# Transformer layer with head attention, causal retention and top-two expert routing

A Trainium2 kernel in raw Bass, and a series of changes to it. Each change is traced through the code, then its result is given.

`run_steps` gives every engine the same software pipeline over items called duos: 16 unrolled steps, a `Fori` loop in groups of four, then trailing steps, with `at(lag)` naming the item that a stage handles in step `s`. A second pipeline over tiles runs the routed experts, and a third applies the last norm. During the unrolled steps the three expert weights are also loaded into `w_new`, measured, scaled and split into fp16 high and low halves, at step 0 and the steps listed in `MEASURE`, `SPLIT` and `FETCH`. The PSUM tensor `TR` holds `X2T`, `LG`, `RANK` and the 128 columns of `SPREAD` that carry a weight's per-partition maxima to all partitions. Explicit semaphores order the engines: a stage waits for its input's count and, itself or through an earlier wait of its engine, for the count that frees the slot it overwrites.

## The inputs

The reference program's inputs, by name, type and shape:

~~~text
x: float32 [128, 64, 128]
ctx_1024: float32 [128, 64, 128]
L0_attn_Wq: float32 [128, 128]
L0_attn_Wk: float32 [128, 128]
L0_attn_Wv: float32 [128, 128]
L0_attn_Wo: float32 [128, 128]
L0_attn_bo: float32 [128]
L0_ffn_gate: float32 [128, 8]
L0_ffn_experts_w1: float32 [8, 128, 512]
L0_ffn_experts_w2: float32 [8, 512, 128]
L0_ffn_experts_w3: float32 [8, 128, 512]
~~~

## The kernel

This version passes the check below. Parts that the changes do not touch are left out, as marked.

~~~python
from contextlib import ExitStack
import numpy as np
import concourse.bass as bass
from concourse import mybir
from concourse.alu_op_type import AluOpType as ALU
ACT = mybir.ActivationFunctionType
AX = mybir.AxisListType
F32 = mybir.dt.float32
F16 = mybir.dt.float16
BF16 = mybir.dt.bfloat16
I32 = mybir.dt.int32
U32 = mybir.dt.uint32
P = 128
S = 64
NH = 16
HD = 8
UNROLL = 4
RING = 4
TILE = 2 * P
ROW = P + 2
EPS = 1e-5
X_SCALE = 2.0 ** 8
W_SCALE = 2.0 ** 14
H_BOUND = 2.0 ** 15
TINY = 1e-15
# ... lines 26 to 63 left out
class Item:
    def __init__(self, eng, i, snaps, off):
        self.eng, self.i, self.snaps, self.off = eng, i, snaps, off
    def slot(self, n):
        return self.off % n
    def number(self, lo=0, hi=None):
        return self.off if self.i is None else self.i * UNROLL + self.off
# ... lines 71 to 88 left out
def wait(item, sem, back=0):
    if item.i is None and item.off + 1 - back <= 0:
        return
    item.eng.wait_ge(sem, item.count(back))
def wait_ahead(item, sem, ahead, n):
    if item.i is None:
        item.eng.wait_ge(sem, min(item.off + 1 + ahead, n))
    else:
        item.eng.wait_ge(sem, item.count(-ahead))
def wait_ring(item, sems, back=0, per=16):
    if item.i is None and item.off - back < 0:
        return
    item.eng.wait_ge(sems[(item.off - back) % RING], item.ring_count(per, back))
def run_steps(eng, n, first, lags, body):
    def alone(s):
        body(lambda lag: Item(eng, None, None, s - lag) if 0 <= s - lag < n else None)
    for s in range(first):
        alone(s)
    if n > first:
        with eng.Fori(0, (n - first) // UNROLL) as i:
            snaps = {}
            for k in range(UNROLL):
                body(lambda lag, k=k: Item(eng, i, snaps, first + k - lag))
    for s in range(n, n + lags):
        alone(s)
def build(nc, x, ctx, w_qkv, wo_by_token, bo, gate, w1, w3, w2, table, where, out):
# ... lines 115 to 120 left out
    A_FIRST = 16
    PE_LAGS, ACT_LAGS, DVE_LAGS, POOL_LAGS, SP_LAGS = 10, 9, 11, 13, 4
    NORM_GAP = 2
    B_FIRST, B_LAGS = 8, 3
    C_SLICES = 4
    n_chunks_c = n_tok // P // C_SLICES
    C_FIRST, C_LAGS = 8, 3
    assert (n_duo - A_FIRST) % UNROLL == 0 and (n_tiles - B_FIRST) % UNROLL == 0
    xs = nc.dram_tensor("routed_rows", [n_exp * (region + TILE), ROW], F32).ap()
    halves = nc.dram_tensor("token_halves", [2 * n_tok + 2 * n_exp * TILE, P], F32).ap()
# ... lines 131 to 136 left out
    with ExitStack() as stack:
        def sb(name, shape, dt=F32):
            return stack.enter_context(nc.sbuf_tensor(name, [P, *shape], dt))
        def ps(name, n):
            return stack.enter_context(nc.psum_tensor(name, [P, n], F32))
        def sem(name):
            return stack.enter_context(nc.semaphore(name))
        def ring_sem(name):
            return [sem(f"{name}{i}") for i in range(RING)]
        tab = sb("tab", [table.shape[1]])
        def const(name):
            a, b = where[name]
            return tab[:, a:b]
# ... lines 150 to 204 left out
        def zero_rows(ap):
            return ap[:, 0:2 * n_exp * ROW].rearrange("p (n c) -> p n c", c=ROW)
        spare_rows = zero_rows(prod_ev[:, :, :, :, :].rearrange("p u i d j -> p (u i d j)"))
        pad_rows = zero_rows(w_new)
        def in_new(at, c):
            return w_new[:, at * RING * 2:(at + c) * RING * 2].rearrange("p (r u c) -> p r u c", r=RING, u=2)
        xg, yw, xh = in_new(0, ROW), in_new(ROW, P), in_new(ROW + P, P)
        x_hl = k_t[:, 0:2, :, :].rearrange("p r u t -> p (r u t)").bitcast(F16).rearrange("p (s k t) -> p s k t", s=2, k=2)
# ... lines 213 to 223 left out
        XT, SC, YY, TR = ps("XT", 512), ps("SC", 512), ps("YY", 512), ps("TR", 512)
        QKV, ST = ps("QKV", 1024), ps("ST", 1024)
        qkv_ps = QKV[:, :].rearrange("p (u c) -> p u c", u=2)[:, :, 0:3 * P]
        XKT, QT, RET = XT[:, 0:2 * P], XT[:, 2 * P:4 * P], ST[:, 0:2 * P]
        YT, Y = YY[:, 0:2 * P], YY[:, 2 * P:4 * P]
        X2T, LG, RANK = TR[:, 0:2 * P], TR[:, 256:256 + 2 * n_exp], TR[:, 288:288 + 3 * n_exp]
        tab_in, small_in = sem("tab_in"), sem("small_in")
        abs_ready = sem("abs_ready")
        w_in = [sem(f"w_in{n}") for n in range(3)]
        max_ready, mats_ready, max_spread, top_ready, top_kept, inv_ready, scale_ready, hi_ready, lo_ready, exp_scales = (
            sem(n) for n in ("max_ready", "mats_ready", "max_spread", "top_ready", "top_kept", "inv_ready", "scale_ready",
                             "hi_ready", "lo_ready", "exp_scales"))
        consts_ready, pool_consts = sem("consts_ready"), sem("pool_consts")
        xt_done, qkv_done, x2t_done, logit_done, yt_done, y_done, rank_done = (
# ... lines 238 to 243 left out
        st_done, o_done, sm_ready = ([sem(f"{n}{u}") for u in range(2)] for n in ("st_done", "o_done", "sm_ready"))
        kt_ready, q8_ready = sem("kt_ready"), sem("q8_ready")
        xt_ready, qkv_ready, e_ready, og_ready, yt_ready, x2t_ready, ex_ready = (
            sem(n) for n in ("xt_ready", "qkv_ready", "e_ready", "og_ready", "yt_ready", "x2t_ready", "ex_ready"))
        qk_ready = [sem(f"qk_ready{u}") for u in range(2)]
        m_ready, den_ready, rden_ready, on_ready = (
            sem(n) for n in ("m_ready", "den_ready", "rden_ready", "on_ready"))
        lg_ready, mx_ready, ix_ready, oh_ready, ohs_ready, dlt_ready = (
            sem(n) for n in ("lg_ready", "mx_ready", "ix_ready", "oh_ready", "ohs_ready", "dlt_ready"))
        res2_ready, stat2_ready, mv2_ready, res1_ready, stat1_ready, mv1_ready = (
            sem(n) for n in ("res2_ready", "stat2_ready", "mv2_ready", "res1_ready", "stat1_ready", "mv1_ready"))
        nb_ready, x1_ready, x2_ready, dn_ready, w1_ready, w2_ready = (
            sem(n) for n in ("nb_ready", "x1_ready", "x2_ready", "dn_ready", "w1_ready", "w2_ready"))
        xqa_ready, xqb_ready, xq_ready = (sem(n) for n in ("xqa_ready", "xqb_ready", "xq_ready"))
        posf_ready, cnt_ready, posw_ready, pos_ready = (
            sem(n) for n in ("posf_ready", "cnt_ready", "posw_ready", "pos_ready"))
        xka_ready, xkb_ready, xk_ready, id_ready = (
            sem(n) for n in ("xka_ready", "xkb_ready", "xk_ready", "id_ready"))
# ... lines 262 to 279 left out
        def stand(it, n):
            wait(it, marked[n], 1)
            if n < 4:
                it.eng.memset(marks[:, n:n + 1], 0.0).then_inc(marked[n], 1)
            else:
                it.eng.tensor_tensor(marks[:, n:n + 1], half_c[:, 0:1], half_c[:, 0:1], ALU.add).then_inc(marked[n], 1)
        def absolute(n):
            return (w1_hl, w3_hl, w2_hl)[n][:, :, :].rearrange("p k i -> p (k i)").bitcast(F32)
        def norm_slot(c, d):
            return c.slot(2) if c else (d.off + NORM_GAP) % 2
        def wait_norms(c, d, sem, back=0):
            if c:
                wait(c, sem, back)
            else:
                wait(d, sem, back - NORM_GAP)
        def at_step(at, n):
            it = at(0)
            return it is not None and it.i is None and it.off == n
        MEASURE, SPLIT, FETCH = (2, 6, 9), (4, 8, 11), (5, 9)
        SPREAD = TR[:, 3 * P:4 * P]
        def swapped(ap):
            return couples(ap)[:, :, ::-1]
        def couples(ap):
            return ap.rearrange("p (e w) -> p e w", w=2)
        def twice(ap):
            return ap.unsqueeze(1).to_broadcast([P, 2, ap.shape[1]])
        block = stack.enter_context(nc.Block())
        @block.sync
        def _(eng):
            eng.dma_start(tab[:, :], table).then_inc(tab_in, 16)
            eng.dma_start(w_qkv_sb[:, :], w_qkv).then_inc(small_in, 16)
            eng.dma_start(wo_sb[:, :, :], wo_by_token).then_inc(small_in, 16)
            eng.dma_start(bo_sb[:, :], bo).then_inc(small_in, 16)
            eng.dma_start(gate_sb[:, :], gate).then_inc(small_in, 16)
            eng.wait_ge(pool_consts, 2)
            def step(at):
                if it := at(0):
                    wait(it, xt_done, RING)
                    eng.dma_start(x_sb[:, it.slot(RING), :, :], x_duos[it.number()]).then_inc(x_in[it.slot(RING)], 16)
                if it := at(3):
                    r = it.slot(RING)
                    wait(it, y_done, RING)
                    for u in range(2):
                        eng.dma_start(x_res[S * u:S * u + S, r, :, :], x_rows[it.number()][u]).then_inc(x_res_in[r], 16)
                if it := at(4):
                    r = it.slot(RING)
                    wait(it, xk_ready, RING)
                    eng.dma_start(ctx_sb[:, r, :, :], ctx_duos[it.number()]).then_inc(ctx_in[r], 16)
                    wait(it, o_done[1], RING)
                    for b in range(2):
                        eng.dma_start(ctx_bd[S * b:S * b + S, r, :, b, :], ctx_rows[it.number()][b]).then_inc(ctx_in[r], 16)
            run_steps(eng, n_duo, A_FIRST, SP_LAGS, step)
            eng.wait_ge(pads_ready, 1)
            eng.wait_ge(padi_ready, 1)
            for n in range(n_exp // 2):
                row = eng.value_load(pad_i[0:1, n:n + 1], min_val=n * region, max_val=n * region + n_tok)
                eng.dma_start(xs[bass.ds(row, TILE), :].rearrange("(u p) c -> p u c", p=P),
                              pad_rows[:, 2 * n:2 * n + 2, :]).then_inc(pads_out, 16)
            for r in range(RING):
                eng.wait_ge(routed_out[r], 64 * n_duo // RING)
            eng.wait_ge(pads_out, 16 * n_exp)
            eng.wait_ge(spare_out, 16)
            eng.wait_ge(lo_ready, 3)
            eng.wait_ge(table_ready, 1)
            def load_tile(at):
                if t := at(0):
                    row = eng.value_load(tile_base[0:1, bass.ds(t.number(), 1)], min_val=0, max_val=(n_exp - 1) * TILE + n_exp * region)
                    wait(t, xgt_done, RING)
                    wait(t, xh_ready, RING)
                    wait(t, wt_ready, RING)
                    wait(t, tok_ready, RING)
                    eng.dma_start(xg[:, t.slot(RING), :, :],
                                  xs[bass.ds(row, TILE), :].rearrange("(u p) c -> p u c", p=P)).then_inc(xg_in[t.slot(RING)], 16)
            run_steps(eng, n_tiles, B_FIRST, 0, load_tile)
            for r in range(RING):
                eng.wait_ge(half_out[r], 32 * n_tiles // RING)
            def last_norm(at):
                if c := at(0):
                    wait(c, fout_ready, RING)
                    eng.dma_start(fin[:, c.slot(RING), :, :, :],
                                  half_rows[:, bass.ds(c.number() * C_SLICES, C_SLICES), :, :]).then_inc(fin_in[c.slot(RING)], 16)
            run_steps(eng, n_chunks_c, C_FIRST, 0, last_norm)
        @block.tensor
        def _(eng):
            eng.wait_ge(tab_in, 16)
            eng.wait_ge(small_in, 16 * 4)
            eng.wait_ge(consts_ready, 1)
            def tokens_across(it):
                wait_ring(it, x_in)
                wait(it, q8_ready, 6)
                for u in range(2):
                    mm = eng.transpose(XKT[:, P * u:P * u + P], x_sb[:, it.slot(RING), u, :], ident)
                mm.then_inc(xt_done, 1)
            def project(it):
                wait(it, xt_ready)
                wait(it, qkv_ready, 1)
                wait(it, qk_ready[0], 1)
                wait(it, qk_ready[1], 1)
                for u in range(2):
                    mm = eng.matmul(qkv_ps[:, u, :], x_t[:, it.slot(2), u, :], w_qkv_sb[:, :], start=True, stop=True)
                mm.then_inc(qkv_done, 1)
            def scores(it, u):
                wait(it, qk_ready[u])
                wait(it, e_ready, 1)
                for n in range(HD):
                    mm = eng.matmul(SC[:, 256 * u:256 * u + 256], ident, prod_qk[:, u, n, :],
                                    start=(n == 0 and u == 0), stop=(n == HD - 1), skip_group_check=True)
                mm.then_inc(score_done[u], 1)
            def subtract_max(it):
                wait(it, m_ready)
                eng.matmul(SC[:, :].rearrange("p (i j) -> p i j", j=NH), minus,
                           m_sb[:, :, :].rearrange("p u i -> p (u i)").unsqueeze(2).to_broadcast([P, 2 * NH, NH]),
                           start=False, stop=True, skip_group_check=True).then_inc(sub_done, 1)
            def attention_out(it):
                wait(it, og_ready)
                wait(it, res1_ready, 1)
                for n in range(HD):
                    mm = eng.matmul(YT, wo_sb[:, n, :], o_g[:, :, n, :, :].rearrange("p u g h -> p u (g h)"),
                                    start=(n == 0), stop=(n == HD - 1))
                mm.then_inc(yt_done, 1)
            def residual(it):
                wait(it, yt_ready)
                wait_ring(it, x_res_in, per=32)
                for b in range(2):
                    eng.matmul(Y[:, P * b:P * b + P], y_t[:, b, :, :].rearrange("p u t -> p (u t)"), ident,
                               start=True, stop=False)
                    mm = eng.matmul(Y[:, P * b:P * b + P], ident, x_res[:, it.slot(RING), b, :], start=False, stop=True)
                mm.then_inc(y_done, 1)
            def keys_across(it):
                wait(it, xk_ready)
                wait_ahead(it, xt_ready, 4, n_duo)
                for u in range(2):
                    mm = eng.transpose(XKT[:, P * u:P * u + P], xk[:, u, :], ident)
                mm.then_inc(kt_done, 1)
            def queries_across(it):
                wait(it, xq_ready)
                wait_ahead(it, kt_ready, 1, n_duo)
                for b in range(2):
                    mm = eng.transpose(QT[:, P * b:P * b + P], xq[:, b, :], ident)
                mm.then_inc(qt_done, 1)
            def before_ret_scores(it, u):
                if u == 0:
                    wait(it, q8_ready)
                    wait(it, kt_ready)
                    wait(it, res2_ready, 1)
                else:
                    wait(it, sm_ready[0])
            def ret_scores(it, u):
                for b in range(2):
                    for half in range(2):
                        mm = eng.matmul(ST[S * b:S * b + S, 512 * half:512 * half + 512],
                                        k_t[S * half:S * half + S, it.slot(RING), u, S * b:S * b + S],
                                        q8[S * half:S * half + S, it.slot(2), b, u, :, :].rearrange("p r t -> p (r t)"),
                                        start=True, stop=True)
                mm.then_inc(st_done[u], 1)
            def ret_values(it, u):
# ... lines 436 to 439 left out
                for h in range(NH):
                    mm = eng.matmul(RET[S * u:S * u + S, :].rearrange("p (b c) -> p b c", b=2)[:, :, HD * h:HD * h + HD],
                                    sm[:, u, h, :], ctx_bd[:, it.slot(RING), u, :, HD * h:HD * h + HD],
                                    start=True, stop=True)
                mm.then_inc(o_done[u], 1)
            def rows_across(it):
                wait(it, x2_ready)
                wait(it, lg_ready, 1)
                wait(it, cnt_ready, 2)
                for u in range(2):
                    mm = eng.transpose(X2T[:, P * u:P * u + P], xe[:, it.slot(RING), u, 0, 0:P], ident)
                mm.then_inc(x2t_done, 1)
            def gates(it):
                wait(it, x2t_ready)
                for u in range(2):
                    mm = eng.matmul(LG[:, n_exp * u:n_exp * u + n_exp], x2_t[:, it.slot(2), u, :], gate_sb[:, :],
                                    start=True, stop=True)
                mm.then_inc(logit_done, 1)
            def ranks(it):
                wait(it, ohs_ready)
                wait(it, cnt_ready, 1)
                wait_ahead(it, lg_ready, 1, n_duo)
                o = ohs[:, it.slot(2), :, :]
                eng.matmul(RANK[:, 0:2 * n_exp], before_bf[:, :], o.rearrange("p u e -> p (u e)"),
                           start=True, stop=False, skip_group_check=True)
                eng.matmul(RANK[:, n_exp:2 * n_exp], ones_bf[:, :], o[:, 0, :], start=False, stop=True,
                           skip_group_check=True)
                for u in range(2):
                    mm = eng.matmul(RANK[:, 2 * n_exp:3 * n_exp], ones_bf[:, :], o[:, u, :],
                                    start=(u == 0), stop=(u == 1), skip_group_check=True)
                mm.then_inc(rank_done, 1)
            def spread_max(at):
                for n in range(3):
                    if at_step(at, SPLIT[n]):
                        eng.wait_ge(mats_ready, n + 1)
                        if it := at(8):
                            wait(it, x2t_ready, 1)
                        if it := at(9):
                            wait(it, lg_ready, 1)
                        if it := at(10):
                            wait(it, cnt_ready, 1)
                        eng.matmul(SPREAD, w_mats[:, :], ident, start=True, stop=True).then_inc(max_spread, 1)
                        eng.wait_ge(top_ready, n + 1)
            def step(at):
                spread_max(at)
                if it := at(5):
                    keys_across(it)
                if it := at(9):
                    gates(it)
                if it := at(7):
                    before_ret_scores(it, 1)
                if it := at(2):
                    scores(it, 1)
                if it := at(7):
                    ret_scores(it, 1)
                if it := at(5):
                    residual(it)
                if it := at(10):
                    ranks(it)
                if it := at(2):
                    subtract_max(it)
                if it := at(7):
                    ret_values(it, 0)
                if it := at(6):
                    queries_across(it)
                if it := at(7):
                    ret_values(it, 1)
                if it := at(4):
                    attention_out(it)
                if it := at(6):
                    before_ret_scores(it, 0)
                if it := at(0):
                    tokens_across(it)
                if it := at(6):
                    ret_scores(it, 0)
                if it := at(8):
                    rows_across(it)
                if it := at(1):
                    scores(it, 0)
                if it := at(0):
                    project(it)
            run_steps(eng, n_duo, A_FIRST, PE_LAGS, step)
            eng.wait_ge(lo_ready, 3)
            eng.wait_ge(hi_ready, 3)
            eng.wait_ge(table_ready, 1)
            eng.wait_ge(pos_ready, n_duo)
            eng.wait_ge(res1_ready, n_duo)
            eng.wait_ge(q8_ready, n_duo)
            eng.wait_ge(res2_ready, n_duo)
            XGT, YB = [TR, YY], [XT, SC]
            def hidden_product(out, w_hl, no, x, half):
                for n in range(2):
                    for k, (wp, xp) in enumerate(((0, 0), (0, 1), (1, 0))):
                        mm = eng.matmul(out[:, 512 * half + TILE * n:512 * half + TILE * (n + 1)],
                                        w_hl[:, wp, bass.ds(no * inner + P * (2 * half + n), P)], x_hl[:, x, xp, :],
                                        start=(k == 0), stop=(k == 2))
                return mm
            def tile_step(at):
                t, up, down = at(0), at(1), at(3)
                if up and down:
                    both = eng.value_load(two_exp[0:1, bass.ds(up.number(), 1)], min_val=0, max_val=n_exp * n_exp - 1)
                    up_no, down_no = eng.snap(both // n_exp), eng.snap(both % n_exp)
# ... lines 542 to 544 left out
                if t:
                    wait_ring(t, xg_in)
                    wait(t, xlo_ready, 2)
                    for u in range(2):
                        mm = eng.transpose(XGT[t.slot(2)][:, P * u:P * u + P], xg[:, t.slot(RING), u, 0:P], ident)
                    mm.then_inc(xgt_done, 1)
                if down:
# ... lines 552 to 554 left out
                    for u in range(2):
                        for n in range(n_chunk):
                            cols = bass.ds(down_no * inner + P * n, P)
                            for k, (h, wp) in enumerate(((hid_hi, 0), (hid_lo, 0), (hid_hi, 1))):
                                mm = eng.matmul(YB[down.slot(2)][:, P * u:P * u + P],
                                                h[:, down.slot(2), TILE * n + P * u:TILE * n + P * u + P], w2_hl[:, wp, cols],
                                                start=(n == 0 and k == 0), stop=(n == n_chunk - 1 and k == 2))
                    mm.then_inc(down_done, 1)
                if up:
                    wait(up, xhi_ready)
                    wait(up, xlo_ready)
                    for half in range(2):
                        wait(up, sil_ready[half], 1)
                        hidden_product(QKV, w1_hl, up_no, up.slot(2), half).then_inc(g_done[half], 1)
                        wait(up, hid_ready[half], 1)
                        hidden_product(ST, w3_hl, up_no, up.slot(2), half).then_inc(u_done[half], 1)
            run_steps(eng, n_tiles, B_FIRST, B_LAGS, tile_step)
        @block.scalar
        def _(eng):
            w2_parts = w2.rearrange("e (n p) h -> n p e h", p=P)
            def load_weights(n):
                if n > 0:
                    eng.wait_ge(lo_ready, n)
                if n < 2:
                    eng.dma_start(w_new[:, :].rearrange("p (e i) -> p e i", e=n_exp),
                                  (w1, w3)[n].rearrange("e h i -> h e i")).then_inc(w_in[n], 16)
                else:
                    for k in range(n_chunk):
                        eng.dma_start(w_new[:, :].rearrange("p (e n h) -> p e n h", e=n_exp, n=n_chunk)[:, :, k, :],
                                      w2_parts[k]).then_inc(w_in[n], 16)
            eng.wait_ge(tab_in, 16)
            eng.wait_ge(small_in, 16 * 4)
            def weights(at):
                if at_step(at, 0):
                    load_weights(0)
                    eng.wait_ge(spare_ready, 1)
                    eng.dma_start(xs[n_exp * region:n_exp * (region + TILE), :].rearrange("(n p) c -> p n c", p=P),
                                  spare_rows).then_inc(spare_out, 16)
                for n in range(2):
                    if at_step(at, FETCH[n]):
                        load_weights(n + 1)
                for n in range(3):
                    if at_step(at, SPLIT[n]):
                        eng.wait_ge(scale_ready, n + 1)
                        eng.activation((w1_hl, w3_hl, w2_hl)[n][:, 0, :], w_new[:, :], ACT.Copy,
                                       scale=w_scale[:, n:n + 1]).then_inc(hi_ready, 1)
                for n in range(3):
                    if at_step(at, MEASURE[n]):
                        eng.wait_ge(w_in[n], 16 * (1 if n < 2 else n_chunk))
                        eng.activation(absolute(n), w_new[:, :], ACT.Abs).then_inc(abs_ready, 1)
            def tokens_across(it):
                wait(it, xt_done)
                wait(it, qkv_done, 2)
                eng.copy(x_t[:, it.slot(2), :, :].rearrange("p u t -> p (u t)"), XKT).then_inc(xt_ready, 1)
            def project(it):
                wait(it, qkv_done)
                wait(it, ev_ready[1], RING)
                wait(it, qk_ready[1], RING)
                eng.copy(q_v[:, it.slot(RING), :, :, :], qkv_ps.rearrange("p u (k c) -> p u k c", k=3)[:, :, 0:3:2, :]
                         ).then_inc(qkv_ready, 1)
# ... lines 615 to 620 left out
            def spread_heads(it):
                wait(it, on_ready)
                wait(it, yt_done, 1)
                for g in range(P // NH):
                    ins = eng.activation(o_g[:, :, :, g, :], o_n[:, it.slot(2), :, :, :], ACT.Copy,
                                         scale=const("group")[:, g:g + 1])
                ins.then_inc(og_ready, 1)
            def attention_out(it):
                wait(it, yt_done)
                wait(it, y_done, 1)
                for u in range(2):
                    ins = eng.activation(y_t[:, :, u, :].rearrange("p b (h g) -> p b g h", h=NH),
                                         YT[:, P * u:P * u + P].rearrange("p (b g h) -> p b g h", b=2, h=NH),
                                         ACT.Identity, bias=bo_sb[:, :])
                ins.then_inc(yt_ready, 1)
# ... lines 636 to 650 left out
            def keys_across(it):
                wait(it, kt_done)
                wait(it, st_done[1], RING)
                eng.copy(k_t[:, it.slot(RING), :, :].rearrange("p u t -> p (u t)"), XKT).then_inc(kt_ready, 1)
            def queries_across(it):
                wait(it, qt_done)
                wait(it, st_done[1], 2)
                for r in range(HD):
                    ins = eng.activation(q8[:, it.slot(2), :, :, r, :].rearrange("p b u t -> p (b u) t"),
                                         QT.rearrange("p (n t) -> p n t", t=S), ACT.Copy,
                                         scale=const("of_eight")[:, r:r + 1])
                ins.then_inc(q8_ready, 1)
            def second_norm(it):
                s, r, m = it.slot(2), it.slot(RING), norm_slot(None, it)
# ... lines 665 to 671 left out
            def rows_across(it):
                wait(it, x2t_done)
                wait(it, logit_done, 2)
                eng.copy(x2_t[:, it.slot(2), :, :].rearrange("p u t -> p (u t)"), X2T).then_inc(x2t_ready, 1)
            def second_weight(it):
                wait(it, dlt_ready)
                wait(it, w2_ready, 2)
                eng.activation(ex[:, it.slot(2), :], dlt[:, it.slot(2), :], ACT.Exp).then_inc(ex_ready, 1)
            def step(at):
                if it := at(1):
                    project(it)
                if it := at(8):
                    second_norm(it)
                if it := at(5):
                    keys_across(it)
                if it := at(4):
                    spread_heads(it)
                if it := at(5):
                    residual(it)
                if it := at(9):
                    second_weight(it)
                if it := at(2):
                    exponent(it)
                if it := at(6):
                    queries_across(it)
                weights(at)
                if it := at(8):
                    rows_across(it)
                if it := at(4):
                    attention_out(it)
                if it := at(0):
                    tokens_across(it)
                if it := at(5):
                    first_norm(it)
            run_steps(eng, n_duo, A_FIRST, ACT_LAGS, step)
            eng.wait_ge(pads_ready, 1)
            eng.wait_ge(padi_ready, 1)
# ... lines 709 to 712 left out
            XGT = [TR, YY]
# ... lines 714 to 750 left out
        def _(eng):
# ... lines 752 to 765 left out
            def moments(it, norm, stat, stat_ready, mv_ready):
                wait(it, stat_ready)
                wait(it, nb_ready, 2 - NORM_GAP * norm)
                stand(it, norm)
                slot = norm_slot(None, it) if norm else it.slot(2)
                for u in range(2):
                    ins = eng.bn_aggr(mv[:, slot, norm, u, :], stat[:, it.slot(2), u, :])
                ins.then_inc(mv_ready, 1)
            def weights(at):
                for n in range(3):
                    if at_step(at, MEASURE[n]):
                        eng.wait_ge(abs_ready, n + 1)
                        eng.tensor_reduce(w_high[:, n:n + 1], absolute(n), AX.X, ALU.max).then_inc(max_ready, 1)
                        eng.wait_ge(max_ready, n + 1)
                        if n > 0:
                            eng.wait_ge(max_spread, n)
                        eng.tensor_copy(w_mats[:, :], w_high[:, n:n + 1].to_broadcast([P, P])).then_inc(mats_ready, 1)
                for n in range(3):
                    if at_step(at, SPLIT[n]):
                        eng.wait_ge(hi_ready, n + 1)
                        hl = (w1_hl, w3_hl, w2_hl)[n]
                        eng.scalar_tensor_tensor(out=hl[:, 1, :], in0=w_new[:, :], scalar=w_scale[:, n:n + 1], in1=hl[:, 0, :],
                                                 op0=ALU.mult, op1=ALU.subtract).then_inc(lo_ready, 1)
                if at_step(at, SPLIT[2]):
                    eng.wait_ge(lo_ready, 3)
                    eng.wait_ge(hi_ready, 3)
                    eng.memset(pad_rows[:, :, 0:P + 1], 0.0)
                    eng.tensor_copy(pad_rows[:, :, P + 1], const("spare_ids")[:, 0:2 * n_exp]).then_inc(pads_ready, 1)
            def weight_scales(at):
                for n in range(3):
                    if at_step(at, SPLIT[n]):
                        one = slice(n, n + 1)
                        eng.wait_ge(max_spread, n + 1)
                        eng.tensor_reduce(w_top[:, one], SPREAD, AX.X, ALU.max).then_inc(top_ready, 1)
                        eng.wait_ge(top_ready, n + 1)
                        eng.tensor_scalar(w_max[:, one], w_top[:, one], TINY, None, ALU.max).then_inc(top_kept, 1)
                        eng.wait_ge(top_kept, n + 1)
                        eng.reciprocal(w_inv[:, one], w_max[:, one]).then_inc(inv_ready, 1)
                        eng.wait_ge(inv_ready, n + 1)
                        eng.tensor_scalar(w_scale[:, one], w_inv[:, one], W_SCALE, None, ALU.mult).then_inc(scale_ready, 1)
            def products(it, u):
                wait(it, qkv_ready)
# ... lines 808 to 813 left out
            def score_max(it):
# ... lines 815 to 817 left out
                sc = SC[:, :].rearrange("p (u i j) -> p (u i) j", u=2, j=NH)
                eng.tensor_reduce(m_sb[:, :, :].rearrange("p u i -> p (u i)"), sc, AX.X, ALU.max).then_inc(m_ready, 1)
            def denominator(it):
                wait(it, e_ready)
# ... lines 822 to 825 left out
            def one_over(it):
                wait(it, den_ready)
                wait(it, on_ready, 2)
                eng.reciprocal(r_den[:, it.slot(2), :, :], den[:, :, :]).then_inc(rden_ready, 1)
            def weighted(it, u):
                wait(it, ev_ready[u])
                wait(it, on_ready, 1)
                eng.tensor_reduce(o_raw[:, u, :], prod_ev[:, u, :, :, :], AX.X, ALU.add).then_inc(oraw_ready[u], 1)
            def divide(it):
                wait(it, rden_ready)
# ... lines 836 to 851 left out
            def mask(it, u):
                wait(it, st_done[u])
                wait(it, o_done[u], 1)
                eng.tensor_tensor(sm[:, u, :, :], ST[:, :].rearrange("p (h t) -> p h t", t=S),
                                  causal.unsqueeze(1).to_broadcast([P, NH, S]), ALU.mult).then_inc(sm_ready[u], 1)
            def second_residual(it):
                s = it.slot(2)
                wait(it, o_done[0])
                wait(it, o_done[1])
                wait(it, x1_ready)
                wait(it, x2_ready, 2)
                wait(it, stat2_ready, 2)
                eng.tensor_tensor(res2[:, s, :, :], RET.rearrange("p (b c) -> p b c", b=2), x1[:, s, :, :],
                                  ALU.add).then_inc(res2_ready, 1)
            def logits(it):
                wait(it, logit_done)
                wait(it, ix_ready, 2)
                eng.tensor_copy(lg[:, it.slot(2), :, :].rearrange("p u e -> p (u e)"), LG).then_inc(lg_ready, 1)
            def top_values(it):
                s = it.slot(2)
                wait(it, lg_ready)
                wait(it, dlt_ready, 2)
                stand(it, 2)
                for u in range(2):
                    ins = eng.max(mx8[:, s, u, :], lg[:, s, u, :])
                ins.then_inc(mx_ready, 1)
            def top_places(it):
                s = it.slot(2)
                wait(it, mx_ready)
                wait(it, ex_ready, 2)
                eng.tensor_tensor(dlt[:, s, :], mx8[:, s, :, 1], mx8[:, s, :, 0], ALU.subtract).then_inc(dlt_ready, 1)
                for u in range(2):
                    ins = eng.max_index(ix8[:, s, u, :], mx8[:, s, u, :], lg[:, s, u, :])
                ins.then_inc(ix_ready, 1)
            def one_hot(it):
                s = it.slot(2)
                wait(it, ix_ready)
                wait(it, posw_ready, 2)
                for u in range(2):
                    ins = eng.tensor_tensor(oh[:, s, u, :, :], twice(const("iota_e")),
                                            ix8[:, s, u, 0:2].unsqueeze(2).to_broadcast([P, 2, n_exp]), ALU.is_equal)
                ins.then_inc(oh_ready, 1)
# ... lines 894 to 898 left out
            def weight_sum(it):
                wait(it, ex_ready)
                wait(it, w1_ready, 2)
                eng.tensor_scalar(dn[:, it.slot(2), :], ex[:, it.slot(2), :], 1.0, None, ALU.add).then_inc(dn_ready, 1)
            def first_weight(it):
                wait(it, dn_ready)
                wait_ring(it, routed_out, RING, 64)
                eng.reciprocal(xe[:, it.slot(RING), :, 0, P], dn[:, it.slot(2), :]).then_inc(w1_ready, 1)
# ... lines 907 to 910 left out
            def places(it):
                wait(it, rank_done)
                wait(it, cnt_ready, 1)
                wait(it, posw_ready, 1)
                eng.tensor_tensor(posf[:, :, :], RANK[:, 0:2 * n_exp].rearrange("p (u e) -> p u e", u=2),
                                  twice(cnt[:, :]), ALU.add).then_inc(posf_ready, 1)
            def counts(it):
                wait(it, posf_ready)
                eng.tensor_tensor(cnt[:, :], RANK[:, 2 * n_exp:3 * n_exp], cnt[:, :], ALU.add).then_inc(cnt_ready, 1)
            def chosen_places(it):
                wait(it, posf_ready)
# ... lines 922 to 924 left out
            def positions(it):
                wait(it, posw_ready)
                wait_ring(it, routed_out, RING, 64)
                with nc.allow_low_precision(reason="whole numbers below 2**24"):
                    eng.tensor_reduce(pos[:, it.slot(RING), :], posw[:, :, :, :].rearrange("p u k e -> p (u k) e"),
                                      AX.X, ALU.add).then_inc(pos_ready, 1)
            def step(at):
                if it := at(11):
                    places(it)
                if it := at(4):
                    weighted(it, 0)
                if it := at(11):
                    chosen_places(it)
                    positions(it)
                if it := at(2):
                    products(it, 1)
                if it := at(6):
                    spread(it, res1, stat1, res1_ready, stat1_ready, mv1_ready)
                if it := at(3):
                    denominator(it)
                if it := at(11):
                    counts(it)
                if it := at(10):
                    weight_sum(it)
                if it := at(6):
                    moments(it, 0, stat1, stat1_ready, mv1_ready)
                if it := at(10):
                    first_weight(it)
                    one_hot(it)
                if it := at(8):
                    second_residual(it)
                weight_scales(at)
                if it := at(3):
                    one_over(it)
                if it := at(8):
                    spread(it, res2, stat2, res2_ready, stat2_ready, mv2_ready)
                    moments(it, 1, stat2, stat2_ready, mv2_ready)
                if it := at(4):
                    weighted(it, 1)
                if it := at(7):
                    mask(it, 0)
                if it := at(10):
                    chosen(it)
                c, d = at(6), at(6 + NORM_GAP)
                if c or d:
                    norm_shift(c, d)
                if it := at(4):
                    divide(it)
                if it := at(10):
                    second_weight(it)
                if it := at(9):
                    logits(it)
                if it := at(1):
                    products(it, 0)
                if it := at(9):
                    top_values(it)
                if it := at(2):
                    score_max(it)
                if it := at(7):
                    mask(it, 1)
                if it := at(9):
                    top_places(it)
                weights(at)
            run_steps(eng, n_duo, A_FIRST, DVE_LAGS, step)
            links = [0]
            def link(ins):
                links[0] += 1
                ins.then_inc(chain, 1)
                eng.wait_ge(chain, links[0])
# ... lines 994 to 998 left out
            eng.wait_ge(exp_scales, 1)
            eng.wait_ge(cnt_ready, n_duo)
            eng.wait_ge(xk_ready, n_duo)
            eng.tensor_copy(pad_i[:, :], cnt[:, :]).then_inc(padi_ready, 1)
            one = slice(0, 1)
# ... lines 1004 to 1033 left out
            XGT, YB = [TR, YY], [XT, SC]
# ... lines 1035 to 1177 left out
            def step(at):
                c, d = at(7), at(7 + NORM_GAP)
                if c or d:
                    one_over_std(c, d)
                if it := at(6):
                    keys(it)
                if it := at(13):
                    scatter(it, 1)
                if it := at(5):
                    keys_by_sin(it)
                if it := at(7):
                    queries_by_cos(it)
                if it := at(12):
                    row_ids(it)
                if it := at(7):
                    queries_by_sin(it)
                    queries(it)
                if it := at(5):
                    keys_by_cos(it)
                if it := at(4):
                    weighted(it, 1)
                if it := at(12):
                    scatter(it, 0)
                if it := at(3):
                    weighted(it, 0)
                c, d = at(6), at(6 + NORM_GAP)
                if c or d:
                    variances(c, d)
# ... lines 1206 to 1226 left out
def kernel(x, ctx_1024, L0_attn_Wq, L0_attn_Wk, L0_attn_Wv, L0_attn_Wo, L0_attn_bo, L0_ffn_gate,
# ... lines 1228 to 1250 left out
    aps = {n: nc.dram_tensor(n, a.shape, mybir.dt.from_np(a.dtype), kind="ExternalInput").ap() for n, a in arrays.items()}
    out = nc.dram_tensor("out", (n_tok, P), F32, kind="ExternalOutput").ap()
# ... lines 1253 to 1256 left out
~~~

## The check

Each version is built for the chip and then run in the instruction-level simulator with its race detector on. The run must end, and the outputs must be finite and agree with the reference within bounds. A version can fail by a data race (a PSUM bank conflict among them), a semaphore race, a deadlock, NaN or inf, wrong values, a read of memory that it has not written, or a refusal by the build. The simulator fills memory that was never written with NaN and refuses most reads of bytes that still belong to an earlier tile.

## Change 1, to the kernel above

~~~diff
--- before.py
+++ after.py
@@ -295,7 +295,7 @@
         def at_step(at, n):
             it = at(0)
             return it is not None and it.i is None and it.off == n
-        MEASURE, SPLIT, FETCH = (2, 6, 9), (4, 8, 11), (5, 9)
+        MEASURE, SPREAD_MAX, SPLIT, FETCH = (2, 6, 9), (3, 7, 10), (4, 8, 11), (5, 9)
         SPREAD = TR[:, 3 * P:4 * P]
         def swapped(ap):
             return couples(ap)[:, :, ::-1]
@@ -468,20 +468,7 @@
                     mm = eng.matmul(RANK[:, 2 * n_exp:3 * n_exp], ones_bf[:, :], o[:, u, :],
                                     start=(u == 0), stop=(u == 1), skip_group_check=True)
                 mm.then_inc(rank_done, 1)
-            def spread_max(at):
-                for n in range(3):
-                    if at_step(at, SPLIT[n]):
-                        eng.wait_ge(mats_ready, n + 1)
-                        if it := at(8):
-                            wait(it, x2t_ready, 1)
-                        if it := at(9):
-                            wait(it, lg_ready, 1)
-                        if it := at(10):
-                            wait(it, cnt_ready, 1)
-                        eng.matmul(SPREAD, w_mats[:, :], ident, start=True, stop=True).then_inc(max_spread, 1)
-                        eng.wait_ge(top_ready, n + 1)
             def step(at):
-                spread_max(at)
                 if it := at(5):
                     keys_across(it)
                 if it := at(9):
@@ -512,12 +499,25 @@
                     tokens_across(it)
                 if it := at(6):
                     ret_scores(it, 0)
+                for n in range(3):
+                    if at_step(at, SPREAD_MAX[n] + 1):
+                        eng.wait_ge(top_ready, n + 1)
                 if it := at(8):
                     rows_across(it)
                 if it := at(1):
                     scores(it, 0)
                 if it := at(0):
                     project(it)
+                for n in range(3):
+                    if at_step(at, SPREAD_MAX[n]):
+                        eng.wait_ge(mats_ready, n + 1)
+                        if it := at(8):
+                            wait(it, x2t_ready)
+                        if it := at(9):
+                            wait(it, lg_ready)
+                        if it := at(10):
+                            wait(it, cnt_ready)
+                        eng.matmul(SPREAD, w_mats[:, :], ident, start=True, stop=True).then_inc(max_spread, 1)
             run_steps(eng, n_duo, A_FIRST, PE_LAGS, step)
             eng.wait_ge(lo_ready, 3)
             eng.wait_ge(hi_ready, 3)
@@ -953,7 +953,6 @@
                     one_hot(it)
                 if it := at(8):
                     second_residual(it)
-                weight_scales(at)
                 if it := at(3):
                     one_over(it)
                 if it := at(8):
@@ -984,6 +983,7 @@
                     mask(it, 1)
                 if it := at(9):
                     top_places(it)
+                weight_scales(at)
                 weights(at)
             run_steps(eng, n_duo, A_FIRST, DVE_LAGS, step)
             links = [0]
~~~

The change issues the `SPREAD` matmul at the end of the Tensor engine's steps in `SPREAD_MAX`, waits for `top_ready` one step later, and calls `weight_scales` near the end of the Vector engine's step. Two things are to be checked: whether the waits on `max_spread`, `top_ready` and `scale_ready` form no cycle, and whether Tensor engine writes to `TR` stay apart from the read of `SPREAD`.

`weights` raises `mats_ready` to `n + 1` in Vector steps 2, 6 and 9, the matmul ends Tensor steps 3, 7 and 10, and `weight_scales` takes `max_spread` in Vector steps 4, 8 and 11. Behind the `top_ready` wait stand only `rows_across`, `scores(it, 0)` and `project`, which serve later Vector steps. Step 10's `wait(it, cnt_ready)` needs `counts` of item 0, called ahead of `weight_scales` in Vector step 11. No cycle forms.

In Tensor step 11, `gates` of item 2 and `ranks` of item 1 precede the `top_ready` wait, and both write `TR`. `logits` awaits that `gates`. For `ranks`, `places` awaits only `rank_done` of 1, while item 1 raises it to 2. `mask(it, 1)` of item 4 brings the Vector engine up to `ret_scores(it, 1)`; `residual` and `ranks` come after that.

The reduce of `SPREAD` waits for `max_spread` of 3, so nothing orders it against `ranks`. The Trainium skill's page "PSUM — Partial Sum Buffer" states that two engines on one bank and quadrant collide even at disjoint columns.

Verdict: it fails with a data race.

Result: the version failed with a data race.

~~~text
PsumBankConflict: PSUM bank conflict (core 0): DVE READ(TR) and the earlier PE WRITE(TR) both use PSUM bank 3, partitions 0-31, and nothing orders them: the earlier instruction is PE instruction #512 and engine DVE is only synchronized with PE instructions through #504. Two engines may not access one 2048-byte PSUM bank within the same 32-partition quadrant at the same time, reads included and whether or not their bytes overlap (here partitions 0-127 on PE and 0-127 on DVE): the bank is one single-ported RAM per partition and the hardware does not arbitrate. On trn2 the NEFF runs to completion and NRT reports TRAINIUM_NC_ERROR_TYPE_PSUM_COLLISION (NRT_EXEC_COMPLETED_WITH_ERR, code 1004), a colliding read can return corrupted data and a colliding Activation or DVE write is mostly dropped; measured for every pairing of a PE write, an Activation read or write and a DVE read or write in one block, clean across quadrants and across banks. Order the two with a semaphore wait, or put them on different banks. (neuron-cc's scheduler fences such pairs, in a pass concourse does not run; Tile serializes the accesses to each PSUM bank.)
[cut]
~~~

## Change 2, to the kernel above

~~~diff
--- before.py
+++ after.py
@@ -472,12 +472,6 @@
                 for n in range(3):
                     if at_step(at, SPLIT[n]):
                         eng.wait_ge(mats_ready, n + 1)
-                        if it := at(8):
-                            wait(it, x2t_ready, 1)
-                        if it := at(9):
-                            wait(it, lg_ready, 1)
-                        if it := at(10):
-                            wait(it, cnt_ready, 1)
                         eng.matmul(SPREAD, w_mats[:, :], ident, start=True, stop=True).then_inc(max_spread, 1)
                         eng.wait_ge(top_ready, n + 1)
             def step(at):
~~~

The change removes the waits on `x2t_ready`, `lg_ready` and `cnt_ready` in front of the `SPREAD` matmul in `spread_max`. Two things are to be checked: whether every earlier read of `X2T`, `LG` and `RANK` is ordered before that matmul by the waits that remain, and whether no accumulation in bank `TR` is open when its `start=True` takes effect.

`spread_max` opens Tensor steps 4, 8 and 11. The first other writer of `TR`, `rows_across` of item 0, is issued in step 8 behind it, so only step 11 has such reads to order. In step 10 `rows_across` of item 2 waits for `lg_ready` of 2 and `cnt_ready` of 1. That covers `logits` of items 0 and 1, `counts` of item 0 and, through `posf_ready`, `places` of item 0.

The last `X2T` read is the Scalar copy of item 2. `project` of item 10 ends Tensor step 10 and waits for `xt_ready` of 11, raised by Scalar `tokens_across` behind that copy. The Trainium skill's page "PSUM — Partial Sum Buffer" states that ScalarE's queue is strict FIFO, so the copy is over.

`gates` uses `start=True, stop=True`, and `ranks` of item 0 ends with `stop=(u == 1)` in step 10. `ranks` of item 1 begins behind `spread_max`. Matmuls complete in program order, so no group is open, and the `top_ready` wait holds later `TR` writes behind the reduce.

Verdict: it passes the check.

Result: the version passed the check.

## Change 3, on top of change 2

~~~diff
--- before.py
+++ after.py
@@ -295,7 +295,7 @@
         def at_step(at, n):
             it = at(0)
             return it is not None and it.i is None and it.off == n
-        MEASURE, SPLIT, FETCH = (2, 6, 9), (4, 8, 11), (5, 9)
+        MEASURE, SPREAD_MAX, SPLIT, FETCH = (2, 6, 9), (3, 7, 10), (4, 8, 11), (5, 9)
         SPREAD = TR[:, 3 * P:4 * P]
         def swapped(ap):
             return couples(ap)[:, :, ::-1]
@@ -468,14 +468,7 @@
                     mm = eng.matmul(RANK[:, 2 * n_exp:3 * n_exp], ones_bf[:, :], o[:, u, :],
                                     start=(u == 0), stop=(u == 1), skip_group_check=True)
                 mm.then_inc(rank_done, 1)
-            def spread_max(at):
-                for n in range(3):
-                    if at_step(at, SPLIT[n]):
-                        eng.wait_ge(mats_ready, n + 1)
-                        eng.matmul(SPREAD, w_mats[:, :], ident, start=True, stop=True).then_inc(max_spread, 1)
-                        eng.wait_ge(top_ready, n + 1)
             def step(at):
-                spread_max(at)
                 if it := at(5):
                     keys_across(it)
                 if it := at(9):
@@ -506,12 +499,25 @@
                     tokens_across(it)
                 if it := at(6):
                     ret_scores(it, 0)
+                for n in range(3):
+                    if at_step(at, SPREAD_MAX[n] + 1):
+                        eng.wait_ge(top_ready, n + 1)
                 if it := at(8):
                     rows_across(it)
                 if it := at(1):
                     scores(it, 0)
                 if it := at(0):
                     project(it)
+                for n in range(3):
+                    if at_step(at, SPREAD_MAX[n]):
+                        eng.wait_ge(mats_ready, n + 1)
+                        if it := at(8):
+                            wait(it, x2t_ready)
+                        if it := at(9):
+                            wait(it, lg_ready)
+                        if it := at(10):
+                            wait(it, cnt_ready)
+                        eng.matmul(SPREAD, w_mats[:, :], ident, start=True, stop=True).then_inc(max_spread, 1)
             run_steps(eng, n_duo, A_FIRST, PE_LAGS, step)
             eng.wait_ge(lo_ready, 3)
             eng.wait_ge(hi_ready, 3)
@@ -978,6 +984,7 @@
                     mask(it, 1)
                 if it := at(9):
                     top_places(it)
+                weight_scales(at)
                 weights(at)
             run_steps(eng, n_duo, A_FIRST, DVE_LAGS, step)
             links = [0]
~~~

The change moves the `SPREAD` matmul to the end of the steps in `SPREAD_MAX`, with its `top_ready` wait one step later, and adds a `weight_scales` call before `weights` in the Vector step. Two things are to be checked: whether the Tensor engine can reach that matmul before the Vector engine needs `max_spread`, and whether `scale_ready` reaches `n + 1` only after column `n` of `w_scale` is written.

`mats_ready` of 1 comes from Vector step 2, ahead of the matmul ending Tensor step 3. Tensor steps 7 and 10 first need `res2_ready` of 1 and 4, raised by `second_residual` of items 0 and 3 in Vector steps 8 and 11, and step 10 needs `cnt_ready` of 1 from `counts`. All these calls precede the first `weight_scales`, so the Tensor engine reaches the matmul.

`weight_scales` is now called twice in Vector step 4, so `scale_ready` reaches 2 with only column 0 of `w_scale` written. The Scalar wait for 2 in step 8 is therefore already met.

An earlier break lies in step 4. The first call brings `top_ready` to 1. The second call issues its reduce into `w_top[:, one]`, then waits for 1, which already stands, so its `tensor_scalar` reads `w_top` unordered with that reduce. On a chip this pair is harmless, because `SPREAD` is unchanged and the same number is stored. In step 8 `top_ready` already stands at 2, and column 1 can be read stale.

Verdict: it fails with a data race.

Result: the version failed with a data race.

~~~text
RaceCondition: Single-core race (core 0)
READ(w_top) without proper synchronization with prior op WRITE(w_top) which is DVE instruction #30, but this READ is only synchronized with DVE instructions through #25.
Prior Instruction I-7145 : DVE TensorReduce wait:S[max_spread]>=1 out=[dt.float32@w_top_set:[[3, 128], [1, 1]]] in=[dt.float32@TR_set+384:[[512, 128], [1, 128]]] op=AluOpType.max axis=AxisListType.X  update:S[top_ready]++1
Current Instruction I-7147 : DVE TensorScalarPtr wait:S[top_ready]>=1 out=[dt.float32@w_max_set:[[3, 128], [1, 1]]] in=[dt.float32@w_top_set:[[3, 128], [1, 1]], 0.000000000000001] op0=AluOpType.max reverse0=False op1=AluOpType.bypass reverse1=False apply_transpose=False is_tensor_scalar_addr=False is_scalar_tensor_tensor=False is_tensor_tensor_scan=False negate_second_output=False  update:S[top_kept]++1
~~~

## Change 4, to the kernel above

~~~diff
--- before.py
+++ after.py
@@ -295,7 +295,7 @@
         def at_step(at, n):
             it = at(0)
             return it is not None and it.i is None and it.off == n
-        MEASURE, SPLIT, FETCH = (2, 6, 9), (4, 8, 11), (5, 9)
+        MEASURE, SPREAD_MAX, SPLIT, FETCH = (2, 6, 9), (3, 7, 10), (4, 8, 11), (5, 9)
         SPREAD = TR[:, 3 * P:4 * P]
         def swapped(ap):
             return couples(ap)[:, :, ::-1]
@@ -366,7 +366,7 @@
             eng.wait_ge(consts_ready, 1)
             def tokens_across(it):
                 wait_ring(it, x_in)
-                wait(it, q8_ready, 6)
+                wait(it, q8_ready, 7)
                 for u in range(2):
                     mm = eng.transpose(XKT[:, P * u:P * u + P], x_sb[:, it.slot(RING), u, :], ident)
                 mm.then_inc(xt_done, 1)
@@ -407,7 +407,7 @@
                 mm.then_inc(y_done, 1)
             def keys_across(it):
                 wait(it, xk_ready)
-                wait_ahead(it, xt_ready, 4, n_duo)
+                wait_ahead(it, xt_ready, 5, n_duo)
                 for u in range(2):
                     mm = eng.transpose(XKT[:, P * u:P * u + P], xk[:, u, :], ident)
                 mm.then_inc(kt_done, 1)
@@ -417,14 +417,14 @@
                 for b in range(2):
                     mm = eng.transpose(QT[:, P * b:P * b + P], xq[:, b, :], ident)
                 mm.then_inc(qt_done, 1)
-            def before_ret_scores(it, u):
+            def ret_scores(it, u):
                 if u == 0:
                     wait(it, q8_ready)
                     wait(it, kt_ready)
                     wait(it, res2_ready, 1)
                 else:
                     wait(it, sm_ready[0])
-            def ret_scores(it, u):
+                eng.wait_ge(small_in, 16 * 4)
                 for b in range(2):
                     for half in range(2):
                         mm = eng.matmul(ST[S * b:S * b + S, 512 * half:512 * half + 512],
@@ -468,26 +468,11 @@
                     mm = eng.matmul(RANK[:, 2 * n_exp:3 * n_exp], ones_bf[:, :], o[:, u, :],
                                     start=(u == 0), stop=(u == 1), skip_group_check=True)
                 mm.then_inc(rank_done, 1)
-            def spread_max(at):
-                for n in range(3):
-                    if at_step(at, SPLIT[n]):
-                        eng.wait_ge(mats_ready, n + 1)
-                        if it := at(8):
-                            wait(it, x2t_ready, 1)
-                        if it := at(9):
-                            wait(it, lg_ready, 1)
-                        if it := at(10):
-                            wait(it, cnt_ready, 1)
-                        eng.matmul(SPREAD, w_mats[:, :], ident, start=True, stop=True).then_inc(max_spread, 1)
-                        eng.wait_ge(top_ready, n + 1)
             def step(at):
-                spread_max(at)
                 if it := at(5):
                     keys_across(it)
                 if it := at(9):
                     gates(it)
-                if it := at(7):
-                    before_ret_scores(it, 1)
                 if it := at(2):
                     scores(it, 1)
                 if it := at(7):
@@ -507,17 +492,28 @@
                 if it := at(4):
                     attention_out(it)
                 if it := at(6):
-                    before_ret_scores(it, 0)
+                    ret_scores(it, 0)
                 if it := at(0):
                     tokens_across(it)
-                if it := at(6):
-                    ret_scores(it, 0)
+                for n in range(3):
+                    if at_step(at, SPREAD_MAX[n] + 1):
+                        eng.wait_ge(top_ready, n + 1)
                 if it := at(8):
                     rows_across(it)
                 if it := at(1):
                     scores(it, 0)
                 if it := at(0):
                     project(it)
+                for n in range(3):
+                    if at_step(at, SPREAD_MAX[n]):
+                        eng.wait_ge(mats_ready, n + 1)
+                        if it := at(8):
+                            wait(it, x2t_ready)
+                        if it := at(9):
+                            wait(it, lg_ready)
+                        if it := at(10):
+                            wait(it, cnt_ready)
+                        eng.matmul(SPREAD, w_mats[:, :], ident, start=True, stop=True).then_inc(max_spread, 1)
             run_steps(eng, n_duo, A_FIRST, PE_LAGS, step)
             eng.wait_ge(lo_ready, 3)
             eng.wait_ge(hi_ready, 3)
@@ -678,6 +674,7 @@
                 wait(it, w2_ready, 2)
                 eng.activation(ex[:, it.slot(2), :], dlt[:, it.slot(2), :], ACT.Exp).then_inc(ex_ready, 1)
             def step(at):
+                weights(at)
                 if it := at(1):
                     project(it)
                 if it := at(8):
~~~

The change alters two wait distances around `XKT`, merges `before_ret_scores` into `ret_scores`, moves the `SPREAD` matmul, and adds a `weights` call opening the Scalar step. Two things are to be checked: whether the Scalar engine's loads and splits match the counts awaited on `w_in` and `hi_ready`, and whether the `xt_ready` count awaited in `keys_across` needs only transposes issued before it.

The Scalar `step` now calls `weights(at)` first and still calls it ahead of `rows_across`. In step 0 `at_step(at, 0)` holds both times, and stages with a lag have no item there. `load_weights(0)` skips its wait because of `if n > 0`, so two `dma_start`s write `w_new` from `w1` and bring `w_in[0]` to 32. Between them stand only the `spare_ready` wait and the `spare_rows` transfer; nothing waits for `w_in[0]`. The Trainium skill's page "DMA: Bandwidth & Descriptors" states that one queue does not order two DMAs and that a shared semaphore's 16 can mix both, so the Abs pass's wait proves neither landed. `hi_ready` likewise gains 2 per split.

`keys_across` of item 0 in Tensor step 5 now awaits `xt_ready` of 6. Item 5's transposes are issued later in step 5, so the engine would wait on itself. That deadlock comes later: `project` of item 0 needs Scalar `tokens_across`, which follows both loads. The unordered writes of `w_new` are met first.

Verdict: it fails with a data race.

Result: the version failed with a data race.

~~~text
RaceCondition: Single-core race (core 0)
WRITE(w_new) without proper synchronization with prior op WRITE(w_new) that updates w_in0 to 16, but this WRITE only waited on w_in0 >= 0. Both are SDMA packets (numbered per (queue, engine) ring, over the whole run, in the order their producers registered them): prior is packets on HWDGE queue of Activation (qActDynamicHW) engines 0,1,2,3,4,5,6,7,8,9,10,11,12,13,14,15 (#0 on engine 0); current is packets on HWDGE queue of Activation (qActDynamicHW) engines 0,1,2,3,4,5,6,7,8,9,10,11,12,13,14,15 (#2 on engine 0): same ring (engine 0), but no packet from #0 up to (not including) #2 carries DMB o [cut]
[cut]
~~~
